# A change to a kernel

A Trainium2 kernel in raw Bass. Each change is traced through the code before it is run; then its result is given, and at the end why.

## The kernel

This version passes the check below. Parts that the changes do not touch are left out, as marked.

~~~python
from contextlib import ExitStack
import concourse.bass as bass
from concourse import mybir
F32 = mybir.dt.float32
I32 = mybir.dt.int32
BF16 = mybir.dt.bfloat16
ALU = mybir.AluOpType
ACT = mybir.ActivationFunctionType
AX = mybir.AxisListType
ds = bass.ds
P = 128
N = 12500
E = 400000
D = 16
EP = E // P
NT = -(-N // P)
NP = NT * P
CH = 125
NCH = EP // CH
SUB = 25
FULL = N // NT
REST = N - FULL * NT
BIG = 1e30
# ... lines 24 to 29 stand in the diff
class Chain:
    def __init__(self, eng, sem, base=0):
        self.eng, self.sem, self.base, self.n = eng, sem, base, 0
    def __call__(self, ins):
        ins.then_inc(self.sem, 1)
        self.n += 1
        self.eng.wait_ge(self.sem, self.base + self.n)
# ... lines 37 to 47 left out
def first(k, n):
    return isinstance(k, int) and k < n
class Kernel:
# ... lines 51 to 54 left out
    def sb(self, name, shape, dt=F32, ctx=None):
        self.uid += 1
        return (ctx or self.ctx).enter_context(self.nc.sbuf_tensor(f"{name}_{self.uid}", shape, dt))
    def ps(self, name, shape, ctx):
        self.uid += 1
        return ctx.enter_context(self.nc.psum_tensor(f"{name}_{self.uid}", shape, F32))
    def sem(self, name, ctx):
        self.uid += 1
        s = ctx.enter_context(self.nc.semaphore(f"{name}_{self.uid}"))
        if s.num in self.sem_seen:
            self.sem_old.append(s)
        self.sem_seen.add(s.num)
        return s
# ... lines 68 to 76 left out
    def dram(self, name, shape, dt=F32):
        return self.nc.dram_tensor(name, shape, dt, kind="Internal").ap()
    def setup(self):
        nc, t = self.nc, self.t
        sb = self.sb
        self.ident = sb("ident", [P, P])
# ... lines 83 to 85 left out
        self.sidx = sb("sidx", [P, EP], I32)
        self.X = sb("X", [P, NT, D])
        self.H = sb("H", [P, NT, D])
        self.end_i = sb("end_i", [P, NT], I32)
        self.start_i = sb("start_i", [P, NT], I32)
        self.deg_d = sb("deg_d", [P, NT])
        self.deg_s = sb("deg_s", [P, NT])
        self.dst0_i = sb("dst0_i", [P, 1], I32)
        self.fe_i = sb("fe_i", [P, 1], I32)
        self.cont = sb("cont", [P, P])
# ... lines 96 to 104 stand in the diff
            dstf = sb("dstf", [P, EP], F32, c)
            io = sb("iota_node", [P, NT + 1], F32, c)
# ... lines 107 to 112 stand in the diff
            pq = self.ps("bc", [P, 512], c)
            NB = EP // SUB
            samp = sb("samp", [P, NB], F32, c)
            samples = self.dram("samples", (P, NB))
            with self.block() as block:
# ... lines 118 to 146 left out
                def _(g):
                    g.memset(self.ident[:], 0.0).then_inc(s_pool, 1)
# ... lines 149 to 155 stand in the diff
                                    base=0, pattern=[[-1, P]], channel_multiplier=1).then_inc(s_pool, 1)
                @block.vector
                def _(v):
# ... lines 159 to 164 left out
                    v.tensor_copy(self.srcf[:], self.sidx[:])
# ... lines 166 to 177 stand in the diff
            row0 = sb("row0", [P, P], F32, c)
# ... lines 179 to 284 left out
    def linear(self, X, K, W, M, Y, bias=None, add=False):
        nc = self.nc
        C, GT = {16: (7, 14), 32: (2, 14), 48: (2, 2)}.get(K, (1, 7))
        groups, turns = NT // GT, GT // C
        KC, MC = C * K, C * M
        assert groups * GT == NT and turns * C == GT and KC <= P and GT * M <= 512
        with ExitStack() as c:
# ... lines 292 to 301 left out
            with self.block() as block:
# ... lines 303 to 351 left out
                def _(v):
                    v.memset(WB[:], 0.0).then_inc(s_z, 1)
                    def store(g, b):
                        y = Y[:, ds(g * GT, GT), 0:M]
                        src = py[b][:, 0:GT * M].rearrange("p (a m) -> p a m", m=M)
# ... lines 357 to 384 left out
        R = W + heads
# ... lines 386 to 495 left out
    def gat_edges(self, tab, WT, heads, F, starts, rows, ad_col, histogram):
        nc = self.nc
        W = heads * (F + 1)
        R = W + heads
        with ExitStack() as c:
# ... lines 501 to 523 left out
                LOf = sb("src_low", [P, CH], BF16)
                HIf = sb("src_high", [P, CH], BF16)
                io = sb("iota_bf", [P, P], BF16)
                ioi = sb("iota_int", [P, P], I32)
# ... lines 528 to 531 left out
                s_io, s_oh, s_ohu = (sem(x) for x in ("iota", "onehots_ready", "onehots_used"))
                assert NT * P >= N and NT <= P
            with self.block() as block:
# ... lines 535 to 556 left out
                def _(v):
# ... lines 558 to 581 left out
                    def compute(k, b):
# ... lines 583 to 610 left out
                        for h in range(heads):
                            w(v.tensor_tensor(PR[:], G[b][:, :, heads:heads + F].rearrange("p c f -> p f c"),
                                              bcast(X[:, 1, h, :].unsqueeze(1), [P, F, CH]), ALU.mult))
                            for f in range(F + 1):
                                col = h * (F + 1) + f
                                ins = v.tensor_tensor_scan(OUT[b][:, :, col], X[:, 0, h, :], X[:, 1, h, :] if f == 0 else PR[:, f - 1, :],
# ... lines 617 to 676 left out
    def gat_nodes(self, TN, heads, F, ad_col, rows, S):
        nc = self.nc
        W = heads * (F + 1)
# ... lines 680 to 731 left out
    def layer0(self):
        nc, t = self.nc, self.t
        F2 = 32
        with ExitStack() as c:
# ... lines 736 to 776 left out
            with ExitStack() as c2:
                T1 = self.sb("T1", [P, NT, 6 + D], F32, c2)
                Y = self.sb("alphas", [P, NT, 6], F32, c2)
# ... lines 780 to 815 left out
    def scatter_buffers(self, c, find_first):
# ... lines 817 to 842 stand in the diff
            last.then_inc(o.s_row, 1)
        if not first(k, 1):
            pe.wait_ge(o.s_eq, k * o.groups)
        pe.wait_ge(o.s_src, k + 1)
# ... lines 847 to 853 stand in the diff
            if not first(k, 1) or q >= 1:
                pe.wait_ge(o.s_sv, k * o.groups + q)
            for j in range(n):
                last = pe.matmul(o.sum_ps[:, q % 2, j * D:(j + 1) * D], o.EQ[q % 2][:, j, :], o.VAL[:, 4 * q + j, :],
                                 start=True, stop=True)
            last.then_inc(o.s_sum, 1)
            if q + 2 < o.groups:
# ... lines 861 to 867 stand in the diff
            v.tensor_tensor(o.EQ[q % 2][:, 0:n, :], o.row_ps[q % 2][:, 0:n * P].rearrange("p (a b) -> p a b", b=P),
                            bcast(o.SRC[:, 4 * q:4 * q + n].unsqueeze(2), [P, n, P]), ALU.is_equal).then_inc(o.s_eq, 1)
            if o.find_first:
                v.wait_ge(o.s_eq, k * o.groups + (q + 1))
                w(v.tensor_tensor(o.EL[:, 0:n, :], o.EQ[q % 2][:, 0:n, :], bcast(self.lower[:].unsqueeze(1), [P, n, P]), ALU.mult))
                w(v.tensor_reduce(o.CNT[:, 4 * q:4 * q + n], o.EL[:, 0:n, :], AX.X, ALU.add))
        if not first(k, 2):
# ... lines 875 to 899 stand in the diff
            g.sem_inc(o.s_pass, 1)
            if not first(k, 1) or q >= SETS:
                g.wait_ge(o.s_add[s], k * (rounds * 8 * PER_SET) + (q - s) * 8 * PER_SET)
                g.sem_inc(o.s_pass, 1)
            if q == 1 and not first(k, 1):
                g.sem_inc(o.s_chunk, 1)
            for i in range(PER_SET):
                j = q * PER_SET + i
                g.indirect_dma_start(self.acc[s * PER_SET + i], bass.IndirectOffsetOnAxis(ap=o.IXS[b][:, j:j + 1], axis=0),
                                     o.SV[b][:, j, :], None, compute_op=ALU.add).then_inc(o.s_add[s], 16)
        if isinstance(k, int) and k == NCH - 1:
            for s in range(SETS):
# ... lines 912 to 917 stand in the diff
            s_in = [self.sem(f"acc_in{i}", c) for i in range(2)]
            s_v, s_z, s_c = (self.sem(n, c) for n in ("summed", "zeros_ready", "cleared"))
# ... lines 920 to 939 stand in the diff
                            v.tensor_tensor(A[:], A[:], B[i % 2][:], ALU.add).then_inc(s_v, 1)
                        else:
                            v.tensor_copy(A[:], B[0][:]).then_inc(s_v, 1)
    def layer1(self):
        nc, t = self.nc, self.t
        HD = 64
        W = D + 1
# ... lines 947 to 1021 left out
    def sheaf_edges(self, rows, W1z, W2b, b1, b2):
        nc = self.nc
        W = D + 1
        SG = 8
        CP = 16 * SG
        with ExitStack() as c:
            sb, sem = (lambda n, s, d=F32: self.sb(n, s, d, c)), (lambda n: self.sem(n, c))
            IX = [sb(f"src_index{b}", [P, CH], I32) for b in range(2)]
            G = [sb(f"gathered{b}", [P, CH, W]) for b in range(2)]
            ST = sb("start_values", [P, CH, W])
            DD = [sb(f"dst_norm{b}", [P, CH]) for b in range(2)]
            DL = [sb(f"last_dst{b}", [P, D]) for b in range(2)]
            SN = sb("src_norm", [P, CH])
# ... lines 1035 to 1041 stand in the diff
            R = [sb(f"hidden{b}", [P, 512]) for b in range(2)]
            D0 = sb("first_dst_rows", [P, W])
# ... lines 1044 to 1052 stand in the diff
            s_o = [sem(f"rows_out{b}") for b in range(2)]
            (s_used, s_v, s_xy, s_t, s_xt, s_pre, s_r, s_vm, s_vc, s_done, s_pass, s_stu) = (sem(x) for x in (
# ... lines 1055 to 1062 left out
            with self.block() as block:
                @block.sync
                def _(sp):
                    def load(k, b):
# ... lines 1067 to 1069 left out
                        sp.dma_start(IX[b][:], srcv[:, ds(at, CH)]).then_inc(s_ix[b], 16)
                        if not first(k, 1):
# ... lines 1072 to 1077 stand in the diff
                    def gather(k, b):
                        g.wait_ge(s_ix[b], (k - b) * 8 + 16)
                        g.sem_inc(s_pass, 1)
# ... lines 1081 to 1085 left out
                    chunks(g, NCH, 3, gather)
                    for k in (NCH - 2, NCH - 1):
                        self.scatter_pool(g, o, k, k % 2)
                @block.tensor
# ... lines 1090 to 1095 stand in the diff
                            for i in range(4):
                                last = pe.transpose(tp[:, i * P:(i + 1) * P],
# ... lines 1098 to 1110 stand in the diff
                                n = q * 4 + j
                                if not first(k, 1) or n >= 2:
                                    pe.wait_ge(s_r, k * (4 * SG) + (n - 1))
                                pe.matmul(pre[j % 2][:], W1z[:, j, :], XT[:], start=True, stop=True).then_inc(s_pre, 1)
# ... lines 1115 to 1122 stand in the diff
                        at = k * CH if isinstance(k, int) else a.snap(k * CH)
                        for q in range(SG):
                            a.wait_ge(s_t, k * SG + (q + 1))
                            if not first(k, 1) or q >= 1:
                                a.wait_ge(s_pre, k * (4 * SG) + 4 * q)
                            nc.scalar.activation(XT[:], tp[:], ACT.Copy).then_inc(s_xt, 1)
                            for j in range(4):
                                n = q * 4 + j
                                a.wait_ge(s_pre, k * (4 * SG) + (n + 1))
# ... lines 1132 to 1141 stand in the diff
                def _(v):
                    w0 = Chain(v, s_v)
                    v.memset(XY[:], 0.0)
                    v.memset(DD[1][:], 0.0)
# ... lines 1146 to 1151 stand in the diff
                        m = k * 8 + 16 - 8 * b if not isinstance(k, int) else 16 * (k // 2 + 1)
# ... lines 1153 to 1156 left out
                        else:
                            v.wait_ge(s_vc, k * SG)
                            w(v.tensor_copy(tt[:, 0:1, 0], DD[1 - b][:, CH - 1:CH]))
                        v.tensor_tensor_scan(DD[b][:], sm, ST[:, :, 0], DD[1 - b][:, CH - 1:CH], ALU.mult, ALU.add)
                        for f in range(D):
                            ins = v.tensor_tensor_scan(XY[:, 0:CH, D + f], sm, ST[:, :, 1 + f], DL[1 - b][:, f:f + 1], ALU.mult, ALU.add)
                        w(ins)
                        v.tensor_copy(DL[b][:], XY[:, CH - 1, D:2 * D]).then_inc(s_stu, 1)
                        v.wait_ge(s_g[b], m * CH)
                        v.tensor_copy(srcc[:], self.srcf[:, ds(k * CH, CH)])
# ... lines 1167 to 1175 stand in the diff
                        VV, XX = V[:, 0:CH, :], XY[:, 0:CH, :]
                        spread = lambda ap: bcast(ap.unsqueeze(3), [P, CH, 2, D])
                        w(v.tensor_tensor(Q[:], VV, VV, ALU.mult))
                        w(v.tensor_reduce(n2[:], pair(Q[:]), AX.X, ALU.add))
                        w(v.tensor_scalar(n2[:], n2[:], 1e-24, None, ALU.max))
                        w(v.reciprocal(n2[:], n2[:]))
                        w(v.tensor_tensor(Q[:], VV, XX, ALU.mult))
# ... lines 1183 to 1199 stand in the diff
                            v.wait_ge(s_o[b], m - 16)
                        for f in range(D):
                            ins = v.tensor_tensor_scan(OUT[b][:, :, f], sm, Q[:, :, D + f], OUT[1 - b][:, CH - 1, f:f + 1], ALU.mult, ALU.add)
                        w(ins)
# ... lines 1204 to 1212 stand in the diff
        nc, t = self.nc, self.t
        NE_ = 8
        W = D + 1
        with ExitStack() as c:
            sb = lambda n, s: self.sb(n, s, F32, c)
            Wm = sb("W_message", [D * NE_, D])
# ... lines 1219 to 1243 left out
            with ExitStack() as c2:
                A = self.sb("src_sums", [P, NT, D], F32, c2)
                B = self.sb("messages", [P, NT, D], F32, c2)
                OP = self.sb("outer", [P, NT, P], F32, c2)
                U = self.sb("update", [P, NT, D], F32, c2)
                self.sum_accumulators(A, False)
                self.linear(A, D, Wl[:], D, B)
                for half in range(2):
                    s_v = self.sem("outer_ready", c2)
                    with self.block() as block:
                        @block.vector
                        def _(v):
                            for i in range(8):
                                ins = v.tensor_tensor(OP[:, :, i * D:(i + 1) * D], B[:],
# ... lines 1258 to 1273 left out
    def message_edges(self, Wm, NE_):
        nc = self.nc
        W = D + 1
        norm = (D * NE_) ** -0.5
        with ExitStack() as c:
            sb, sem = (lambda n, s, d=F32: self.sb(n, s, d, c)), (lambda n: self.sem(n, c))
            ST = [sb(f"start_values{b}", [P, CH, W]) for b in range(2)]
            EA = [sb(f"edge_attr{b}", [P, CH, NE_]) for b in range(2)]
            XF = [sb(f"dst_features{b}", [P, CH, D]) for b in range(2)]
            PM = [sb(f"outer{b}", [P, 4, D, NE_]) for b in range(2)]
            PT = [sb(f"outerT{b}", [P, 512]) for b in range(2)]
            D0 = sb("first_dst_rows", [P, W])
# ... lines 1286 to 1299 stand in the diff
            with self.block() as block:
                @block.sync
                def _(sp):
                    def load(k, b):
                        at, used = held(sp, k * CH, k - 1)
                        if not first(k, 2):
                            sp.wait_ge(s_used, used)
# ... lines 1307 to 1312 stand in the diff
                    chunks(g, NCH, 3, lambda k, b: self.scatter_pool(g, o, k, b))
                @block.tensor
                def _(pe):
# ... lines 1316 to 1399 stand in the diff
                        m = k * 16 + 32 - 16 * b if not isinstance(k, int) else 32 * (k // 2 + 1)
                        v.wait_ge(s_in[b], m)
                        if first(k, 1):
# ... lines 1403 to 1436 stand in the diff
            sb = lambda n, s: self.sb(n, s, F32, c)
            self.qtab = self.dram("message_table", (NP, HID))
            self.hidden = self.dram("hidden", (NT // 2, P, 2 * 2 * P))
            rows = [self.dram(f"message_rows{h}", (E + 1, HID // 2)) for h in range(2)]
# ... lines 1441 to 1462 left out
    def message_table(self, b, rowb, ones):
        nc, t = self.nc, self.t
        groups = NT // 2
        with ExitStack() as c:
            sb, sem, ps = (lambda n, s: self.sb(n, s, F32, c)), (lambda n: self.sem(n, c)), (lambda n: self.ps(n, [P, 2, 2 * P], c))
# ... lines 1468 to 1579 left out
    def message_sums(self, rows):
# ... lines 1581 to 1584 left out
        with ExitStack() as c:
# ... lines 1586 to 1597 left out
            with self.block() as block:
# ... lines 1599 to 1619 left out
                def _(v):
                    def scan(k, b):
                        v.wait_ge(s_g[b], turn(k, b, 16 * SUB))
                        base = k * (SUB + 1)
# ... lines 1624 to 1652 left out
        groups = NT // 2
# ... lines 1654 to 1787 left out
~~~

## The check

Each version is built for the chip and then run in the instruction-level simulator with its race detector on. The run must end, and the outputs must be finite and agree with the reference within bounds. A version can fail by a data race, a semaphore race, a deadlock, NaN or inf, wrong values, a read of memory that it has not written, or a refusal by the build. The simulator fills memory that was never written with NaN and refuses most reads of bytes that still belong to an earlier tile.

## Change 1, to the kernel above

~~~diff
--- before.py
+++ after.py
@@ -24,6 +24,8 @@
 HID = 256
 SETS = 2
 PER_SET = 5
+MT = 20
+SC = CH - MT
 assert EP * P == E and NCH * CH == EP
 def bcast(ap, shape):
     return ap.to_broadcast(shape)
@@ -96,9 +98,11 @@
         self.flag = sb("flag", [P, P])
         self.trash = sb("trash", [P, 1])
         self.tail = sb("last_rows", [P, HID])
+        self.iota_f = sb("iota_f", [P, P])
         self.starts3 = self.dram("starts3", (E + NP, 3))
         self.starts1 = self.dram("starts1", (E + NP, 1))
         self.starts17 = self.dram("starts17", (E + NP, D + 1))
+        self.acc_pe = self.dram("acc_matmul", (NP, D))
         self.acc = [self.dram(f"acc{i}", (NP + P, D)) for i in range(SETS * PER_SET)]
         with ExitStack() as c:
             dsti = sb("dsti", [P, EP], I32, c)
@@ -107,6 +111,7 @@
             ioi = sb("iota_node_i", [P, NT + 1], I32, c)
             pi = sb("iota_part_i", [P, 1], I32, c)
             pf = sb("iota_part", [P, 1], F32, c)
+            ifi = sb("iota_int", [P, P], I32, c)
             zer = sb("zeros", [P, 2048], F32, c)
             s_in, s_dve, s_pool, s_pe = (self.sem(x, c) for x in ("loaded", "dve_done", "pool_done", "pe_done"))
             s_z, s_x, s_samp, s_prep = (self.sem(x, c) for x in ("zeroed", "x_loaded", "samples_written", "prepared"))
@@ -149,7 +154,8 @@
                     g.memset(self.lower[:], 1.0).then_inc(s_pool, 1)
                     g.iota(ioi[:], pattern=[[1, NT + 1]], base=0, channel_multiplier=NT).then_inc(s_pool, 1)
                     g.iota(pi[:], pattern=[[0, 1]], base=0, channel_multiplier=1).then_inc(s_pool, 1)
-                    g.wait_ge(s_pool, 4)
+                    g.iota(ifi[:], pattern=[[1, P]], base=0, channel_multiplier=0).then_inc(s_pool, 1)
+                    g.wait_ge(s_pool, 5)
                     g.affine_select(out=self.ident[:], in_=self.ident[:], compare_op=ALU.not_equal, fill=1.0,
                                     base=0, pattern=[[-1, P]], channel_multiplier=1).then_inc(s_pool, 1)
                     g.affine_select(out=self.lower[:], in_=self.lower[:], compare_op=ALU.is_gt, fill=0.0,
@@ -166,12 +172,13 @@
                     v.tensor_copy(self.dst0_i[:], dsti[:, 0:1])
                     v.memset(self.same[:, 0:1], 0.0)
                     v.tensor_tensor(self.same[:, 1:EP], dstf[:, 1:EP], dstf[:, 0:EP - 1], ALU.is_equal)
-                    v.wait_ge(s_pool, 4)
+                    v.wait_ge(s_pool, 5)
+                    v.tensor_copy(self.iota_f[:], ifi[:])
                     v.tensor_copy(io[:], ioi[:])
                     v.tensor_copy(pf[:], pi[:]).then_inc(s_dve, 1)
                 @block.tensor
                 def _(pe):
-                    pe.wait_ge(s_pool, 6)
+                    pe.wait_ge(s_pool, 7)
                     pe.wait_ge(s_dve, 3)
                     pe.matmul(pq[:, 0:P], bcast(dstf[:, 0:1], [P, P]), self.ident[:], start=True, stop=True)
                     pe.matmul(pq[:, P:2 * P], bcast(dstf[:, EP - 1:EP], [P, P]), self.ident[:], start=True, stop=True).then_inc(s_pe, 1)
@@ -817,26 +824,70 @@
         sb, sem = (lambda n, s, d=F32: self.sb(n, s, d, c)), (lambda n: self.sem(n, c))
         o = type("Scatter", (), {})()
         o.find_first = find_first
-        o.groups = -(-CH // 4)
-        o.VAL = sb("edge_values", [P, CH, D])
-        o.SV = [sb(f"column_sums{b}", [P, CH, D]) for b in range(2)]
-        o.IXS = [sb(f"sum_rows{b}", [P, CH], I32) for b in range(2)]
+        o.groups = -(-SC // 4)
+        if not find_first:
+            o.VAL = sb("edge_values", [P, CH, D])
+        o.SV = [sb(f"column_sums{b}", [P, SC, D]) for b in range(2)]
+        o.IXS = [sb(f"sum_rows{b}", [P, SC], I32) for b in range(2)]
         o.nq = 2 if find_first else 4
         o.EQ = [sb(f"equal_src{b}", [P, 4, P]) for b in range(o.nq)]
         if find_first:
             o.EL = sb("equal_earlier", [P, 4, P])
-            o.CNT = sb("earlier", [P, CH])
-            o.DT = sb("row_change", [P, CH])
-        o.row_ps = [self.ps(f"src_row{b}", [P, 512], c) for b in range(2)]
-        o.sum_ps = self.ps("column_sum", [P, 2, 256], c)
+            o.CNT = sb("earlier", [P, SC])
+            o.DT = sb("row_change", [P, SC])
+        o.NO = MT if find_first else 2
+        o.LOI = sb("src_bits", [P, MT], I32)
+        o.LO = [sb(f"src_low{b}", [P, MT]) for b in range(2)]
+        o.HI = [sb(f"src_high{b}", [P, MT]) for b in range(2)]
+        o.OL = sb("low_onehot", [P, o.NO, P])
+        o.OH = sb("high_onehot", [P, o.NO, NT], BF16)
+        o.MV = [sb(f"placed_values{b}", [P, D, NT]) for b in range(2)]
+        o.acc = self.ps("node_sums", [P, 4, 512], c)
         o.s_val, o.s_row, o.s_eq, o.s_sum, o.s_sv, o.s_ixs, o.s_chunk, o.s_pass = (sem(x) for x in (
             "edge_values_ready", "src_rows_ready", "equality_ready", "sums_ready", "sums_copied", "sum_rows_ready",
             "chunk_added", "pool_passed"))
+        o.s_oh, o.s_mv, o.s_tile, o.s_out, o.s_kept = (sem(x) for x in (
+            "onehots_ready", "values_placed", "tile_summed", "node_sums_copied", "node_sums_out"))
         o.s_add = [self.dsem(f"added{s}") for s in range(SETS)]
         return o
+    def src_bits(self, v, w, o, src, b):
+        w(v.tensor_copy(o.LOI[:], src))
+        w(v.tensor_scalar(o.LOI[:], o.LOI[:], P - 1, None, ALU.bitwise_and))
+        w(v.tensor_copy(o.LO[b][:], o.LOI[:]))
+        w(v.tensor_copy(o.LOI[:], src))
+        w(v.tensor_scalar(o.LOI[:], o.LOI[:], 7, None, ALU.logical_shift_right))
+        w(v.tensor_copy(o.HI[b][:], o.LOI[:]))
+    def onehot(self, v, o, b, i):
+        r = i % o.NO
+        v.tensor_scalar(o.OL[:, r, :], self.iota_f[:], o.LO[b][:, i:i + 1], None, ALU.is_equal)
+        return v.tensor_scalar(o.OH[:, r, :], self.iota_f[:, 0:NT], o.HI[b][:, i:i + 1], None, ALU.is_equal)
+    def place(self, a, o, k, i, value):
+        n = k * MT + i
+        if not (first(k, 1) and i < 2):
+            a.wait_ge(o.s_tile, n - 1)
+        for d in range(D):
+            last = self.nc.scalar.activation(o.MV[i % 2][:, d, :], o.OH[:, i % o.NO, :], ACT.Copy, scale=value(d))
+        last.then_inc(o.s_mv, 1)
+    def tile_sum(self, pe, o, k, i):
+        n = k * MT + i
+        pe.wait_ge(o.s_mv, n + 1)
+        for m in range(4):
+            last = pe.matmul(o.acc[:, m, 0:4 * NT], o.OL[:, i % o.NO, :], o.MV[i % 2][:, 4 * m:4 * m + 4, :].rearrange("p d h -> p (d h)"),
+                             start=first(k, 1) and i == 0, stop=False, skip_group_check=True)
+        last.then_inc(o.s_tile, 1)
+    def keep_sums(self, v, o):
+        v.wait_ge(o.s_tile, NCH * MT)
+        kept = o.MV[0][:].rearrange("p d h -> p (d h)").rearrange("p (h d) -> p h d", d=D)
+        for m in range(4):
+            v.tensor_copy(kept[:, :, 4 * m:4 * m + 4], o.acc[:, m, 0:4 * NT].rearrange("p (d h) -> p h d", d=4)).then_inc(o.s_out, 1)
+    def store_sums(self, sp, o):
+        sp.wait_ge(o.s_out, 4)
+        kept = o.MV[0][:].rearrange("p d h -> p (d h)").rearrange("p (h d) -> p h d", d=D)
+        sp.dma_start(self.acc_pe.rearrange("(h p) d -> p h d", p=P), kept).then_inc(o.s_kept, 16)
+        sp.wait_ge(o.s_kept, 16)
     def scatter_pe(self, pe, o, k):
         def rows(q):
-            n = min(4, CH - 4 * q)
+            n = min(4, SC - 4 * q)
             for j in range(n):
                 last = pe.matmul(o.row_ps[q % 2][:, j * P:(j + 1) * P], bcast(o.SRC[:, 4 * q + j:4 * q + j + 1], [P, P]),
                                  self.ident[:], start=True, stop=True)
@@ -847,7 +898,7 @@
         rows(0)
         rows(1)
         for q in range(o.groups):
-            n = min(4, CH - 4 * q)
+            n = min(4, SC - 4 * q)
             pe.wait_ge(o.s_eq, k * o.groups + (q + 1))
             if q == 0:
                 pe.wait_ge(o.s_val, k + 1)
@@ -861,7 +912,7 @@
                 rows(q + 2)
     def scatter_dve(self, v, w, o, k, b):
         for q in range(o.groups):
-            n = min(4, CH - 4 * q)
+            n = min(4, SC - 4 * q)
             v.wait_ge(o.s_row, k * o.groups + (q + 1))
             if not first(k, 1) or q >= 2:
                 v.wait_ge(o.s_sum, k * o.groups + (q - 1))
@@ -875,25 +926,25 @@
             v.wait_ge(o.s_chunk, k - 1)
         if o.find_first:
             w(v.tensor_scalar(o.CNT[:], o.CNT[:], 0.5, None, ALU.is_gt))
-            w(v.tensor_scalar(o.DT[:], o.SRC[:], -1.0, self.trash[:], ALU.mult, ALU.add))
+            w(v.tensor_scalar(o.DT[:], o.SRC[:, 0:SC], -1.0, self.trash[:], ALU.mult, ALU.add))
             w(v.tensor_tensor(o.DT[:], o.DT[:], o.CNT[:], ALU.mult))
-            w(v.tensor_tensor(o.IXS[b][:], o.DT[:], o.SRC[:], ALU.add))
-            w(v.tensor_copy(self.sidx[:, ds(k * CH, CH)], o.IXS[b][:]))
+            w(v.tensor_tensor(o.IXS[b][:], o.DT[:], o.SRC[:, 0:SC], ALU.add))
+            w(v.tensor_copy(self.sidx[:, ds(k * CH, SC)], o.IXS[b][:]))
             v.sem_inc(o.s_ixs, 1)
         else:
-            v.tensor_copy(o.IXS[b][:], self.sidx[:, ds(k * CH, CH)]).then_inc(o.s_ixs, 1)
+            v.tensor_copy(o.IXS[b][:], self.sidx[:, ds(k * CH, SC)]).then_inc(o.s_ixs, 1)
     def scatter_act(self, a, o, k, b):
         if not first(k, 2):
             a.wait_ge(o.s_chunk, k - 1)
         for q in range(o.groups):
-            n = min(4, CH - 4 * q)
+            n = min(4, SC - 4 * q)
             a.wait_ge(o.s_sum, k * o.groups + (q + 1))
             self.nc.scalar.activation(o.SV[b][:, 4 * q:4 * q + n, :], o.sum_ps[:, q % 2, 0:n * D].rearrange("p (a b) -> p a b", b=D),
                                       ACT.Copy).then_inc(o.s_sv, 1)
     def scatter_pool(self, g, o, k, b):
         g.wait_ge(o.s_ixs, k + 1)
-        rounds = CH // PER_SET
-        assert rounds % 2 == 1 and SETS == 2
+        rounds = SC // PER_SET
+        assert rounds * PER_SET == SC and rounds % 2 == 1 and SETS == 2
         for q in range(rounds):
             s = (b + q) % SETS
             g.wait_ge(o.s_sv, k * o.groups + -(-(q + 1) * PER_SET // 4))
@@ -912,6 +963,7 @@
                 g.wait_ge(o.s_add[s], (NCH * rounds + 1 - s) // 2 * 16 * PER_SET)
     def sum_accumulators(self, A, clear):
         nc = self.nc
+        parts = self.acc + [self.acc_pe]
         with ExitStack() as c:
             B = [self.sb(f"acc_in{i}", [P, NT, D], F32, c) for i in range(2)]
             zer = self.sb("zeros", [P, (NP + P) * D // P], F32, c)
@@ -920,20 +972,20 @@
             with self.block() as block:
                 @block.sync
                 def _(sp):
-                    for i, a in enumerate(self.acc):
+                    for i, a in enumerate(parts):
                         if i >= 2:
                             sp.wait_ge(s_v, i - 1)
                         sp.dma_start(B[i % 2][:], a[0:NP, :].rearrange("(p t) w -> p t w", p=P)).then_inc(s_in[i % 2], 16)
                     if clear:
                         sp.wait_ge(s_z, 1)
-                        sp.wait_ge(s_v, len(self.acc))
+                        sp.wait_ge(s_v, len(parts))
                         for a in self.acc:
                             sp.dma_start(a.rearrange("(p c) w -> p (c w)", p=P), zer[:]).then_inc(s_c, 16)
                         sp.wait_ge(s_c, 16 * len(self.acc))
                 @block.vector
                 def _(v):
                     v.memset(zer[:], 0.0).then_inc(s_z, 1)
-                    for i in range(len(self.acc)):
+                    for i in range(len(parts)):
                         v.wait_ge(s_in[i % 2], 16 * (i // 2 + 1))
                         if i:
                             v.wait_ge(s_v, i)
@@ -1035,7 +1087,6 @@
             XY = sb("src_dst", [P, CP, 2 * D])
             V = sb("vectors", [P, CP, 2 * D])
             Q = sb("products", [P, CH, 2 * D])
-            Y = sb("reflected", [P, CH, 2 * D])
             n2, tt = sb("norms", [P, CH, 2]), sb("dots", [P, CH, 2])
             OUT = [sb(f"scanned{b}", [P, CH, D]) for b in range(2)]
             XT = sb("xyT", [P, 512])
@@ -1044,9 +1095,13 @@
             o = self.scatter_buffers(c, True)
             srcc = sb("src_chunk", [P, CH])
             o.SRC = srcc
-            tp = self.ps("xyT_ps", [P, 512], c)
-            pre = [self.ps(f"hidden_ps{b}", [P, 512], c) for b in range(2)]
-            vp = [self.ps(f"vectors_ps{b}", [P, 512], c) for b in range(2)]
+            o.VAL = V[:].rearrange("p c f -> p (c f)")[:, 0:SC * D].rearrange("p (c f) -> p c f", f=D)
+            VP = [sb(f"matmul_values{b}", [P, MT, D]) for b in range(2)]
+            tp = self.ps("xyT_sums_ps", [P, 512], c)
+            pre = [self.ps(f"hidden_row_ps{b}", [P, 512], c) for b in range(2)]
+            vp = self.ps("vectors_ps", [P, 512], c)
+            o.row_ps = pre
+            o.sum_ps = tp[:].rearrange("p (a b) -> p a b", a=2)
             s_ix = [sem(f"index_in{b}") for b in range(2)]
             s_st = sem("starts_in")
             s_g = [self.dsem(f"gathered{b}") for b in range(2)]
@@ -1072,6 +1127,7 @@
                             sp.wait_ge(s_stu, last)
                         sp.dma_start(ST[:], stv[:, ds(at, CH), :]).then_inc(s_st, 16)
                     chunks(sp, NCH, 3, load)
+                    self.store_sums(sp, o)
                 @block.gpsimd
                 def _(g):
                     g.indirect_dma_start(D0[:], None, self.tab17, bass.IndirectOffsetOnAxis(ap=self.dst0_i[:], axis=0)).then_inc(s_d0, 16)
@@ -1090,6 +1146,8 @@
                 def _(pe):
                     def products(k, b):
                         pe.wait_ge(s_xy, k + 1)
+                        if not first(k, 1):
+                            pe.wait_ge(o.s_sv, k * o.groups)
                         for q in range(SG):
                             if not first(k, 1) or q >= 1:
                                 pe.wait_ge(s_xt, k * SG + q)
@@ -1098,13 +1156,13 @@
                                                     XY[:, 16 * q + 4 * i:16 * q + 4 * i + 4, :].rearrange("p a f -> p (a f)"), self.ident[:])
                             last.then_inc(s_t, 1)
                             pe.wait_ge(s_xt, k * SG + (q + 1))
-                            if not first(k, 1) or q >= 2:
-                                pe.wait_ge(s_vc, k * SG + (q - 1))
+                            if not first(k, 1) or q >= 1:
+                                pe.wait_ge(s_vc, k * SG + q)
                             def second(j):
                                 n = q * 4 + j
                                 pe.wait_ge(s_r, k * (4 * SG) + (n + 1))
                                 for i in range(4):
-                                    last = pe.matmul(vp[q % 2][:, (4 * i + j) * 32:(4 * i + j + 1) * 32], R[j % 2][:, i * P:(i + 1) * P],
+                                    last = pe.matmul(vp[:, (4 * i + j) * 32:(4 * i + j + 1) * 32], R[j % 2][:, i * P:(i + 1) * P],
                                                      W2b[:], start=True, stop=True)
                                 last.then_inc(s_vm, 1)
                             for j in range(4):
@@ -1115,8 +1173,15 @@
                                 if j:
                                     second(j - 1)
                             second(3)
+                        if not first(k, 1):
+                            tiles(k - 1)
                         self.scatter_pe(pe, o, k)
+                    def tiles(k):
+                        pe.wait_ge(o.s_oh, k + 1)
+                        for i in range(MT):
+                            self.tile_sum(pe, o, k, i)
                     chunks(pe, NCH, 3, products)
+                    tiles(NCH - 1)
                 @block.scalar
                 def _(a):
                     def step(k, b):
@@ -1132,10 +1197,17 @@
                                 if not first(k, 1) or n >= 2:
                                     a.wait_ge(s_vm, k * (4 * SG) + (n - 1))
                                 nc.scalar.activation(R[j % 2][:], pre[j % 2][:], ACT.Relu, bias=b1[:]).then_inc(s_r, 1)
+                        if not first(k, 1):
+                            tiles(k - 1, 1 - b)
                         self.scatter_act(a, o, k, b)
                         a.wait_ge(s_done, k + 1)
                         a.dma_start(outv[:, ds(at, CH), :], OUT[b][:]).then_inc(s_o[b], 16)
+                    def tiles(k, b):
+                        a.wait_ge(o.s_oh, k + 1)
+                        for i in range(MT):
+                            self.place(a, o, k, i, lambda d: VP[b][:, i, d:d + 1])
                     chunks(a, NCH, 3, step)
+                    tiles(NCH - 1, (NCH - 1) % 2)
                     for b in range(2):
                         a.wait_ge(s_o[b], 16 * ((NCH + 1 - b) // 2))
                 @block.vector
@@ -1146,6 +1218,13 @@
                     v.memset(DL[1][:], 0.0)
                     w0(v.memset(OUT[1][:], 0.0))
                     K = [0]
+                    def onehots(k, b, w):
+                        if not first(k, 1):
+                            v.wait_ge(o.s_tile, k * MT)
+                        for i in range(MT):
+                            ins = self.onehot(v, o, b, i)
+                        w(ins)
+                        v.sem_inc(o.s_oh, 1)
                     def compute(k, b):
                         w = Chain(v, s_v, w0.n + k * K[0] if not first(k, 1) else w0.n)
                         sm = self.same[:, ds(k * CH, CH)]
@@ -1167,9 +1246,12 @@
                         v.tensor_copy(XY[:, 0:CH, 0:D], G[b][:, :, 1:W]).then_inc(s_xy, 1)
                         w(v.tensor_copy(SN[:], G[b][:, :, 0]))
                         v.sem_inc(s_used, 1)
+                        if not first(k, 1):
+                            onehots(k - 1, 1 - b, w)
+                        self.src_bits(v, w, o, srcc[:, SC:CH], b)
                         for q in range(SG):
                             v.wait_ge(s_vm, k * (4 * SG) + 4 * (q + 1))
-                            v.tensor_tensor(V[:, 16 * q:16 * q + 16, :], vp[q % 2][:].rearrange("p (a f) -> p a f", f=2 * D),
+                            v.tensor_tensor(V[:, 16 * q:16 * q + 16, :], vp[:].rearrange("p (a f) -> p a f", f=2 * D),
                                             bcast(b2[:].unsqueeze(1), [P, 16, 2 * D]), ALU.add).then_inc(s_vc, 1)
                         v.wait_ge(s_vc, k * SG + SG)
                         pair = lambda ap: ap.rearrange("p c (a f) -> p c a f", a=2)
@@ -1183,17 +1265,18 @@
                         w(v.tensor_reduce(tt[:], pair(Q[:]), AX.X, ALU.add))
                         w(v.scalar_tensor_tensor(tt[:], tt[:], -2.0, n2[:], ALU.mult, ALU.mult))
                         w(v.tensor_tensor(pair(Q[:]), pair(VV), spread(tt[:]), ALU.mult))
-                        w(v.tensor_tensor(Y[:], XX, Q[:], ALU.add))
-                        w(v.tensor_tensor(Q[:, :, 0:D], V[:, 0:CH, 0:D], Y[:, :, D:2 * D], ALU.mult))
-                        w(v.tensor_tensor(Q[:, :, D:2 * D], V[:, 0:CH, D:2 * D], Y[:, :, 0:D], ALU.mult))
+                        w(v.tensor_tensor(XX, XX, Q[:], ALU.add))
+                        w(v.tensor_tensor(Q[:, :, 0:D], V[:, 0:CH, 0:D], XX[:, :, D:2 * D], ALU.mult))
+                        w(v.tensor_tensor(Q[:, :, D:2 * D], V[:, 0:CH, D:2 * D], XX[:, :, 0:D], ALU.mult))
                         w(v.tensor_reduce(tt[:], pair(Q[:]), AX.X, ALU.add))
                         w(v.scalar_tensor_tensor(tt[:], tt[:], -2.0, n2[:], ALU.mult, ALU.mult))
                         w(v.tensor_tensor(pair(Q[:]), pair(VV), spread(tt[:]), ALU.mult))
-                        w(v.tensor_tensor(Q[:, :, 0:D], Q[:, :, 0:D], Y[:, :, D:2 * D], ALU.add))
-                        w(v.tensor_tensor(Q[:, :, D:2 * D], Q[:, :, D:2 * D], Y[:, :, 0:D], ALU.add))
+                        w(v.tensor_tensor(Q[:, :, 0:D], Q[:, :, 0:D], XX[:, :, D:2 * D], ALU.add))
+                        w(v.tensor_tensor(Q[:, :, D:2 * D], Q[:, :, D:2 * D], XX[:, :, 0:D], ALU.add))
                         if not first(k, 1):
                             v.wait_ge(o.s_sum, k * o.groups)
-                        w(v.tensor_tensor(o.VAL[:], Q[:, :, 0:D], bcast(DD[b][:].unsqueeze(2), [P, CH, D]), ALU.mult))
+                        w(v.tensor_tensor(VP[b][:], Q[:, SC:CH, 0:D], bcast(DD[b][:, SC:CH].unsqueeze(2), [P, MT, D]), ALU.mult))
+                        w(v.tensor_tensor(o.VAL[:, 0:SC, :], Q[:, 0:SC, 0:D], bcast(DD[b][:, 0:SC].unsqueeze(2), [P, SC, D]), ALU.mult))
                         v.sem_inc(o.s_val, 1)
                         w(v.tensor_tensor(Q[:, :, D:2 * D], Q[:, :, D:2 * D], bcast(SN[:].unsqueeze(2), [P, CH, D]), ALU.mult))
                         if not first(k, 2):
@@ -1204,9 +1287,12 @@
                         v.sem_inc(s_done, 1)
                         self.scatter_dve(v, w, o, k, b)
                         if first(k, 1):
-                            K[0] = w.n
+                            K[0] = w.n + 1
+                            w(v.tensor_copy(tt[:, 0:1, 0], DD[b][:, CH - 1:CH]))
                         assert w.n == K[0]
                     chunks(v, NCH, 3, compute)
+                    onehots(NCH - 1, (NCH - 1) % 2, Chain(v, s_v, w0.n + NCH * K[0]))
+                    self.keep_sums(v, o)
                     v.tensor_copy(self.tail[:, 0:D], OUT[(NCH - 1) % 2][:, CH - 1, :])
         self.fixup(rows, D, self.tail)
     def layer2(self):
@@ -1286,14 +1372,17 @@
             o = self.scatter_buffers(c, False)
             srcc = sb("src_chunk", [P, CH])
             o.SRC = srcc
-            tp = [self.ps(f"outerT_ps{b}", [P, 512], c) for b in range(2)]
-            mp = [self.ps(f"message_ps{b}", [P, 512], c) for b in range(2)]
+            tp = self.ps("outerT_ps", [P, 512], c)
+            mp = self.ps("message_ps", [P, 512], c)
+            row_ps = self.ps("src_row", [P, 512], c)
+            sum_ps = self.ps("column_sum", [P, 512], c)
             s_in = [sem(f"inputs_in{b}") for b in range(2)]
             s_used, s_v, s_pm, s_t, s_pt, s_m, s_ms, o.s_src = (sem(x) for x in (
                 "inputs_used", "dve_chain", "outer_ready", "transposed", "transposed_copied", "message_ready",
                 "message_copied", "src_ready"))
             s_d0 = self.dsem("first_dst_in")
-            GR = o.groups
+            GR = -(-CH // 4)
+            GS = o.groups
             LAG = 3
             stv = self.starts17[0:E, :].rearrange("(p c) w -> p c w", p=P)
             eav = self.t["edge_attr_8"].rearrange("(p c) w -> p c w", p=P)
@@ -1307,6 +1396,7 @@
                         sp.dma_start(ST[b][:], stv[:, ds(at, CH), :]).then_inc(s_in[b], 16)
                         sp.dma_start(EA[b][:], eav[:, ds(at, CH), :]).then_inc(s_in[b], 16)
                     chunks(sp, NCH, 3, load)
+                    self.store_sums(sp, o)
                 @block.gpsimd
                 def _(g):
                     g.indirect_dma_start(D0[:], None, self.tab17, bass.IndirectOffsetOnAxis(ap=self.dst0_i[:], axis=0)).then_inc(s_d0, 16)
@@ -1316,84 +1406,102 @@
                     def transposes(k, q):
                         n = min(4, CH - 4 * q)
                         pe.wait_ge(s_pm, k * GR + (q + 1))
-                        if not first(k, 1) or q >= 2:
-                            pe.wait_ge(s_pt, k * GR + (q - 1))
+                        if not first(k, 1) or q >= 1:
+                            pe.wait_ge(s_pt, k * GR + q)
                         for j in range(n):
-                            last = pe.transpose(tp[q % 2][:, j * P:(j + 1) * P], PM[q % 2][:, j].rearrange("p a b -> p (a b)"), self.ident[:])
+                            last = pe.transpose(tp[:, j * P:(j + 1) * P], PM[q % 2][:, j].rearrange("p a b -> p (a b)"), self.ident[:])
                         last.then_inc(s_t, 1)
                     def src_rows(k, q):
-                        n = min(4, CH - 4 * q)
+                        n = min(4, SC - 4 * q)
                         if q == 0:
                             pe.wait_ge(o.s_src, k + 1)
-                        if not first(k, 1) or q >= 2:
-                            pe.wait_ge(o.s_eq, k * GR + (q - 1))
+                        if not first(k, 1) or q >= 1:
+                            pe.wait_ge(o.s_eq, k * GS + q)
                         for j in range(n):
-                            last = pe.matmul(o.row_ps[q % 2][:, j * P:(j + 1) * P], bcast(srcc[:, 4 * q + j:4 * q + j + 1], [P, P]),
+                            last = pe.matmul(row_ps[:, j * P:(j + 1) * P], bcast(srcc[:, 4 * q + j:4 * q + j + 1], [P, P]),
                                              self.ident[:], start=True, stop=True)
                         last.then_inc(o.s_row, 1)
                     def sums(k, q):
-                        n = min(4, CH - 4 * q)
-                        pe.wait_ge(o.s_eq, k * GR + (q + 1))
+                        n = min(4, SC - 4 * q)
+                        pe.wait_ge(o.s_eq, k * GS + (q + 1))
                         pe.wait_ge(s_ms, k * GR + (q + 1))
                         if not first(k, 1) or q >= 1:
-                            pe.wait_ge(o.s_sv, k * GR + q)
+                            pe.wait_ge(o.s_sv, k * GS + q)
                         for j in range(n):
-                            last = pe.matmul(o.sum_ps[:, q % 2, j * D:(j + 1) * D], o.EQ[q % o.nq][:, j, :], o.VAL[:, 4 * q + j, :],
+                            last = pe.matmul(sum_ps[:, j * D:(j + 1) * D], o.EQ[q % o.nq][:, j, :], o.VAL[:, 4 * q + j, :],
                                              start=True, stop=True)
                         last.then_inc(o.s_sum, 1)
                     def products(k, b):
-                        for s in range(GR + LAG):
+                        for s in range(GR + 1):
                             if s < GR:
                                 transposes(k, s)
+                            if s < GS:
                                 src_rows(k, s)
-                            if 1 <= s <= GR:
+                            if 1 <= s:
                                 second(k, s - 1)
-                            if s >= LAG:
+                            if LAG <= s < GS + LAG:
                                 sums(k, s - LAG)
+                            if s < MT and not first(k, 1):
+                                self.tile_sum(pe, o, k - 1, s)
                     def second(k, q):
                         n = min(4, CH - 4 * q)
                         pe.wait_ge(s_pt, k * GR + (q + 1))
-                        if not first(k, 1) or q >= 2:
-                            pe.wait_ge(s_ms, k * GR + (q - 1))
+                        if not first(k, 1) or q >= 1:
+                            pe.wait_ge(s_ms, k * GR + q)
                         for j in range(n):
-                            last = pe.matmul(mp[q % 2][:, j * D:(j + 1) * D], PT[q % 2][:, j * P:(j + 1) * P], Wm[:], start=True, stop=True)
+                            last = pe.matmul(mp[:, j * D:(j + 1) * D], PT[q % 2][:, j * P:(j + 1) * P], Wm[:], start=True, stop=True)
                         last.then_inc(s_m, 1)
                     chunks(pe, NCH, 3, products)
+                    for i in range(MT):
+                        self.tile_sum(pe, o, NCH - 1, i)
                 @block.scalar
                 def _(a):
                     def silu(k, q):
                         n = min(4, CH - 4 * q)
                         a.wait_ge(s_m, k * GR + (q + 1))
                         if q == 0 and not first(k, 1):
-                            a.wait_ge(o.s_sum, k * GR)
-                        ins = nc.scalar.activation(o.VAL[:, 4 * q:4 * q + n, :], mp[q % 2][:, 0:n * D].rearrange("p (a b) -> p a b", b=D),
+                            a.wait_ge(s_ms, k * GR)
+                            a.wait_ge(o.s_sum, k * GS)
+                        ins = nc.scalar.activation(o.VAL[:, 4 * q:4 * q + n, :], mp[:, 0:n * D].rearrange("p (a b) -> p a b", b=D),
                                                    ACT.Silu, scale=norm)
                         ins.then_inc(s_ms, 1)
                     def sums_out(k, q, b):
-                        n = min(4, CH - 4 * q)
+                        n = min(4, SC - 4 * q)
                         if q == 0 and not first(k, 2):
                             a.wait_ge(o.s_chunk, k - 1)
-                        a.wait_ge(o.s_sum, k * GR + (q + 1))
-                        nc.scalar.activation(o.SV[b][:, 4 * q:4 * q + n, :], o.sum_ps[:, q % 2, 0:n * D].rearrange("p (a b) -> p a b", b=D),
+                        a.wait_ge(o.s_sum, k * GS + (q + 1))
+                        nc.scalar.activation(o.SV[b][:, 4 * q:4 * q + n, :], sum_ps[:, 0:n * D].rearrange("p (a b) -> p a b", b=D),
                                              ACT.Copy).then_inc(o.s_sv, 1)
                     def step(k, b):
-                        for s in range(GR + LAG):
+                        for s in range(GR + 1):
                             if s < GR:
                                 n = min(4, CH - 4 * s)
                                 a.wait_ge(s_t, k * GR + (s + 1))
                                 if not first(k, 1) or s >= 2:
                                     a.wait_ge(s_m, k * GR + (s - 1))
-                                nc.scalar.activation(PT[s % 2][:, 0:n * P], tp[s % 2][:, 0:n * P], ACT.Copy).then_inc(s_pt, 1)
-                            if 1 <= s <= GR:
+                                nc.scalar.activation(PT[s % 2][:, 0:n * P], tp[:, 0:n * P], ACT.Copy).then_inc(s_pt, 1)
+                            if 1 <= s:
                                 silu(k, s - 1)
-                            if s >= LAG:
+                            if LAG <= s < GS + LAG:
                                 sums_out(k, s - LAG, b)
+                            if s < MT and not first(k, 1):
+                                placed(k - 1, s)
+                    def placed(k, i):
+                        a.wait_ge(o.s_oh, k * MT + (i + 1))
+                        self.place(a, o, k, i, lambda d: o.VAL[:, SC + i, d:d + 1])
                     chunks(a, NCH, 3, step)
+                    a.wait_ge(s_ms, NCH * GR)
+                    for i in range(MT):
+                        placed(NCH - 1, i)
                 @block.vector
                 def _(v):
                     w0 = Chain(v, s_v)
                     w0(v.memset(XF[1][:], 0.0))
                     K = [0]
+                    def tile_onehot(k, b, i):
+                        if not (first(k, 1) and i < 2):
+                            v.wait_ge(o.s_tile, k * MT + (i - 1))
+                        self.onehot(v, o, b, i).then_inc(o.s_oh, 1)
                     def compute(k, b):
                         w = Chain(v, s_v, w0.n + k * K[0] if not first(k, 1) else w0.n)
                         sm = self.same[:, ds(k * CH, CH)]
@@ -1403,34 +1511,42 @@
                             v.wait_ge(s_d0, 16)
                             w(v.tensor_copy(ST[b][:, 0, :], D0[:]))
                         else:
-                            v.wait_ge(o.s_sum, k * GR)
+                            v.wait_ge(o.s_sum, k * GS)
                             w(v.tensor_copy(srcc[:], self.srcf[:, ds(k * CH, CH)]))
                         if first(k, 1):
                             v.tensor_copy(srcc[:], self.srcf[:, ds(k * CH, CH)])
                         if not first(k, 2):
                             v.wait_ge(o.s_chunk, k - 1)
-                        v.tensor_copy(o.IXS[b][:], self.sidx[:, ds(k * CH, CH)]).then_inc(o.s_ixs, 1)
+                        v.tensor_copy(o.IXS[b][:], self.sidx[:, ds(k * CH, SC)]).then_inc(o.s_ixs, 1)
                         for f in range(D):
                             ins = v.tensor_tensor_scan(XF[b][:, :, f], sm, ST[b][:, :, 1 + f], XF[1 - b][:, CH - 1, f:f + 1], ALU.mult, ALU.add)
                         w(ins)
                         v.sem_inc(o.s_src, 1)
+                        self.src_bits(v, w, o, srcc[:, SC:CH], b)
                         for q in range(GR):
                             n = min(4, CH - 4 * q)
                             if not first(k, 1) or q >= 2:
                                 v.wait_ge(s_t, k * GR + (q - 1))
                             v.tensor_tensor(PM[q % 2][:, 0:n], bcast(XF[b][:, 4 * q:4 * q + n, :].unsqueeze(3), [P, n, D, NE_]),
                                             bcast(EA[b][:, 4 * q:4 * q + n, :].unsqueeze(2), [P, n, D, NE_]), ALU.mult).then_inc(s_pm, 1)
-                            v.wait_ge(o.s_row, k * GR + (q + 1))
-                            if not first(k, 1) or q >= o.nq:
-                                v.wait_ge(o.s_sum, k * GR + (q - o.nq + 1))
-                            v.tensor_tensor(o.EQ[q % o.nq][:, 0:n, :], o.row_ps[q % 2][:, 0:n * P].rearrange("p (a b) -> p a b", b=P),
-                                            bcast(srcc[:, 4 * q:4 * q + n].unsqueeze(2), [P, n, P]), ALU.is_equal).then_inc(o.s_eq, 1)
+                            if q < GS:
+                                n = min(4, SC - 4 * q)
+                                v.wait_ge(o.s_row, k * GS + (q + 1))
+                                if not first(k, 1) or q >= o.nq:
+                                    v.wait_ge(o.s_sum, k * GS + (q - o.nq + 1))
+                                v.tensor_tensor(o.EQ[q % o.nq][:, 0:n, :], row_ps[:, 0:n * P].rearrange("p (a b) -> p a b", b=P),
+                                                bcast(srcc[:, 4 * q:4 * q + n].unsqueeze(2), [P, n, P]), ALU.is_equal).then_inc(o.s_eq, 1)
+                            if q < MT and not first(k, 1):
+                                tile_onehot(k - 1, 1 - b, q)
                         v.wait_ge(s_pm, k * GR + GR)
                         v.sem_inc(s_used, 1)
                         if first(k, 1):
                             K[0] = w.n
                         assert w.n == K[0]
                     chunks(v, NCH, 3, compute)
+                    for i in range(MT):
+                        tile_onehot(NCH - 1, (NCH - 1) % 2, i)
+                    self.keep_sums(v, o)
     def layer3(self):
         nc, t = self.nc, self.t
         with ExitStack() as c:
~~~

### Trace

1. Hunks in order.
 - Constants: MT=20, SC=105.
 - Setup: `iota_f`, DRAM `acc_pe`, temporary `ifi`; one more iota moves the `s_pool` waits 4→5 and 6→7.
 - `scatter_buffers`: buffers sized by SC; new `LOI/LO/HI/OL/OH/MV`, a four-bank `o.acc`, five semaphores; `row_ps`, `sum_ps` and sometimes `VAL` move to the callers.
 - New helpers `src_bits`, `onehot`, `place`, `tile_sum`, `keep_sums`, `store_sums`.
 - Scatter functions: CH→SC.
 - `sum_accumulators`: an eleventh part.
 - `sheaf_edges`: Y removed, XY updated in place, VAL aliased on V, `row_ps`=pre, `sum_ps` on tp, one vp bank, tile work for k-1 inside step k.
 - `message_edges`: tp, mp, row and sum on single banks; GR=32 and GS=27 separated; tile work interleaved.

2. Setup counts. Pool increments are ident, lower, ioi, pi, ifi = 5, then two selects = 7. `v.wait_ge(s_pool, 5)` precedes `tensor_copy(self.iota_f[:], ifi[:])`, and the PE waits 7. `iota_f` is therefore written before any later block. Some lines of this block are left out; nothing printed disagrees.

3. Arithmetic of the split. groups = ceil(105/4) = 27, the last group having one column. rounds = 21, odd, and 21·5 = 105. For round R=21k+q, set s=R%2 has been used (R-s)/2 times, 80 counts each: 840k+40(q-s), exactly the wait. Final counts are 263·80 and 262·80. At q=20 the pool waits ceil(105/4)=27 column sums. These close.

4. Numbers of the tile sum. Low bits p=src&127, high h=src>>7, NT=98. `tile_sum` contracts edges: OL is [128,128], MV four features × 98 = 392 columns, below 512, so each m stays in its bank. `start=first(k,1) and i==0` clears each bank once and writes all 392 columns on all 128 partitions; later matmuls add. The Trainium skill's PSUM page says a `first_mm` clears the bits of its own bank only, and no other tensor shares these four banks. `keep_sums` turns (d h) into h·16+d, and `"(h p) d -> p h d"` stores node 128h+p. `sum_accumulators` reads rows by node. Values agree.

5. Operand legality. `place` runs Copy on a bf16 SBUF tile with a [P,1] fp32 scale, allowed by the ScalarE page's pointer operands. `onehot` compares fp32 with a [P,1] fp32 pointer. The shift and mask act on int32 LOI. Matmul operands are both fp32 in SBUF. The DVE, not DMA, moves acc out of PSUM.

6. PSUM space. Layer 1: acc 4, tp 1, pre 2, vp 1 = 8 banks. Layer 2: 4 plus tp, mp, row, sum = 8. Both fit exactly.

7. SBUF in `sheaf_edges`, in bytes.
 - Function's own: IX 1000, G 17000, ST 8500, DD 1000, DL 128, SN 500, XY 16384, V 16384, Q 16000, n2/tt 2000, OUT 16000, XT 2048, R 4096, D0 68, srcc 500, VP 2560 = 104168.
 - Scatter: SV 13440, IXS 840, EQ 4096, EL 2048, CNT/DT 840, LOI/LO/HI 400, OL 10240, OH 3920, MV 12544 = 48368.
 - Lasting tensors, taking the three unprinted lines as lower, same and srcf: 55208.
 - Sum 207744; W1z, W2b and biases add about 2308, giving 210052 against about 212,800.
 The net growth is 3296 bytes. Other layer 1 allocations are left out, so about 2.8 KB of room is an estimate and a build refusal stays a small risk.

8. Does aliasing VAL on V let the next chunk overwrite values the PE still reads? The explicit `o.s_sum` wait comes only later in the step. But the first V write of chunk k waits `s_vm` ≥ 32k+4, incremented by the PE after `pe.wait_ge(o.s_sv, k * o.groups)`, and every `s_sv` follows its `s_sum`. Column sums of k-1 are finished. Within a chunk, VAL is written after the last `pair(VV)` product, chained. Closed.

9. XY in place. Transposes finish before `s_vm` of the last group, and the reflections follow `s_vc` = 8(k+1). DL was copied from XY earlier. The next chunk rewrites columns 0:125 entirely. The old Y readers all become XX. Closed.

10. Shared banks in layer 1. Transposes of k write tp only after `s_sv`=27k. Sum matmuls follow `s_xt`=8(k+1), and each waits the previous copy. rows(0) and rows(1) write pre after `second(3)` waited the last `s_r`; the next pre write comes after all `s_eq` waits of the previous scatter. vp is rewritten only after `s_vc`=8k+q. No two engines meet in a bank.

11. Layer 1 tiles. `onehots(k-1)` waits `s_tile` ≥ 20(k-1), so all earlier OH and OL readers are done. LO[1-b] was chained one step before. ACT waits `s_oh`=k; VP[1-b] was written before that increment. VP[b] is overwritten at k+2, after `onehots(k+1)` waited `s_tile` ≥ 20(k+1), covering tiles of k. MV slot n waits `s_tile` ≥ n-1, tile n-2. Closed.

12. Could layer 1 lock? DVE places one-hots before its V loop, needing only tiles(k-2), which the PE issued in step k-1. ACT reaches tiles after the last ReLU and PE after `second(3)`; they alternate. The new `s_sv` wait needs `scatter_act(k-1)`, whose pool dependence is unchanged. No cycle.

13. Chain count: for k≥1 one added `w` in onehots; at k=0 `K[0] = w.n + 1` followed by one `w` copy. The six `src_bits` calls occur in every trip. The final Chain has base w0.n+25·K. The assertion holds.

14. Layer 2 trip s=10 of a middle chunk. DVE needs `s_row` 11 from the PE's same step and `s_sum` 7, column sum 6 from PE step 9. Onehot 10 needs tile 8. ACT places 10 after onehot 10, and PE tile 10 comes after its own transposes, rows, second(9) and sums(7). ACT silu(9) needs second(9), issued before that tile. No circular wait. At s=29 sums(26) runs, at s=32 second(31). Ring slots hold over the chunk edge because 20 is even: i=0 waits 20k-1, tile 18.

15. Does `placed(k-1, 0)` read VAL column 105 before silu(26) has landed, as the explicit `a.wait_ge(s_ms, k * GR)` only comes at s=1? At s=0 ACT waits `s_t` = 32k+1. That transpose follows second(k-1,31) on the PE, which waited `s_ms` ≥ 32(k-1)+31, covering silu 0..30. Column 105 belongs to q=26. Later placements follow the full wait. Could silu(k) overwrite them? Columns 104–107 are rewritten at s=27, whereas placements end at s=19 on the same engine, and the tiles' `s_tile` counts passed. Closed.

16. End. Final placements wait `s_ms`=800 and `s_oh`. `keep_sums` waits `s_tile`=500 before reusing MV[0]; SP waits four copies before storing and waits the DMA's 16.

17. No ordering, value or count fault was found. The riskiest access is VAL over V, closed by `pe.wait_ge(o.s_sv, k * o.groups)` ahead of every `s_vm`; the remaining doubt is SBUF space in layer 1. The forecast is a pass.

Verdict before the run: it passes the check (chance of passing: 80 in 100).

### Result

The version passed the check. It also gave the right result on a Trainium2 chip.

## Why change 1 passed

A near version failed with a data race:

~~~text
RaceCondition: Single-core race (core 0)
READ(src_chunk_504) without proper synchronization with prior op WRITE(src_chunk_504) which is DVE instruction #9380, but this READ is only synchronized with DVE instructions through #9379.
Prior Instruction I-34399 : DVE TensorCopy wait:S[dve_chain_512]>=2 out=[dt.float32@src_chunk_504_set:[[125, 128], [1, 125]]] in=[dt.float32@srcf_4_set:[[3125, 128], [1, 125]]] 
Current Instruction I-34401 : DVE TensorCopy out=[dt.int32@src_bits_479_set:[[20, 128], [1, 20]]] in=[dt.float32@src_chunk_504_set+105:[[125, 128], [1, 20]]]  update:S[dve_chain_512]++1
~~~

From that version to this one:

~~~diff
--- before.py
+++ after.py
@@ -1519,9 +1519,9 @@
                             v.wait_ge(o.s_chunk, k - 1)
                         v.tensor_copy(o.IXS[b][:], self.sidx[:, ds(k * CH, SC)]).then_inc(o.s_ixs, 1)
-                        self.src_bits(v, w, o, srcc[:, SC:CH], b)
                         for f in range(D):
                             ins = v.tensor_tensor_scan(XF[b][:, :, f], sm, ST[b][:, :, 1 + f], XF[1 - b][:, CH - 1, f:f + 1], ALU.mult, ALU.add)
                         w(ins)
                         v.sem_inc(o.s_src, 1)
+                        self.src_bits(v, w, o, srcc[:, SC:CH], b)
                         for q in range(GR):
                             n = min(4, CH - 4 * q)
~~~

The change was easiest to break in `message_edges` at the first chunk. There `v.tensor_copy(srcc[:], self.srcf[:, ds(k * CH, CH)])` stands bare under `if first(k, 1):`, with no increment and no wait on its completion, and the new `src_bits` reads `srcc[:, SC:CH]` on the same engine. In later chunks that copy is inside `w(...)`.

The passing version calls `src_bits` after the D scans and their `w(ins)`. The chain count is 1 for the `XF[1]` memset, 2 for the D0 copy and 3 for the last scan. That scan is issued after the `srcc` copy, so the wait for 3 covers the copy too.

The near version calls `src_bits` before the scans. Its message shows exactly this: the write of `src_chunk` waited for `dve_chain` >= 2 and is DVE #9380. The read at offset 105 into `src_bits` is synchronized only through #9379, one instruction short.

The deciding rule comes from the message, and the Trainium skill's VectorE page agrees: its DRAIN does not make a same-engine read-after-write safe, and a semaphore does.

In layer 1, `w(v.tensor_copy(SN[:], G[b][:, :, 0]))` stands between the `srcc` copy and `src_bits`.

The trace in hindsight. The forecast was right. Steps 8, 10, 11, 14 and 15 closed the aliasing, shared-bank and ring-slot risks by waits that stand in the code. The trace did not test the new read of `srcc` by `src_bits` in the first chunk of `message_edges`; step 13 only counted the six calls. That is the place where the near version raced.

Step 2 rested partly on left-out setup lines. Step 7 guessed at three unprinted tensors and the weight sizes. The build that passed settles its doubt about SBUF space: the allocations fit. The run also bears out the chain count of step 13 and the absence of a lock in steps 12 and 14.

To carry over. When a change adds a VectorE read of a tile that an earlier VectorE instruction writes, check for each branch, the first trip included, that a semaphore wait covering that write or an explicit drain stands between them. A bare copy can be covered by the wait on a later instruction of the same engine, so moving the read ahead of that wait removes the cover.
